# A change to a kernel

A Trainium2 kernel in raw Bass. Each change is traced through the code before it is run; then its result is given, and at the end why.

## The inputs

From the reference program:

~~~python
kernel_name = 'mk_gnn_resnorm_d4_gnn_r8_f93c7e'
~~~

The reference program's inputs, by name, type and shape:

~~~text
x: float32 [6250, 128]
src: int32 [106250]
dst: int32 [106250]
edge_type_40: int32 [106250]
L0_gnn_rFeatures: float32 [40, 128]
L0_gnn_relation_weights: float32 [40, 128, 128]
L0_gnn_loop_weight: float32 [128, 128]
L1_gnn_W: float32 [128, 256]
L1_gnn_att_src: float32 [4, 64]
L1_gnn_att_dst: float32 [4, 64]
L1_gnn_bias: float32 [256]
L1_gnn_fc_w: float32 [256, 128]
L1_gnn_fc_b: float32 [128]
L2_gnn_W_proj: float32 [128, 128]
L2_gnn_score_src: float32 [1, 4, 32]
L2_gnn_score_tgt: float32 [1, 4, 32]
L2_gnn_W_skip: float32 [128, 128]
L2_gnn_bias: float32 [128]
~~~

## The kernel

This version passes the check below. Parts that the changes do not touch are left out, as marked.

~~~python
import concourse.bass as bass
from concourse import mybir
from contextlib import ExitStack
fp32 = mybir.dt.float32
bf16 = mybir.dt.bfloat16
i32 = mybir.dt.int32
u8 = mybir.dt.uint8
ALU = mybir.AluOpType
ACT = mybir.ActivationFunctionType
AX = mybir.AxisListType
DVE_ENGINE = [mybir.EngineType.DVE]
PE_ENGINE = [mybir.EngineType.PE]
P = 128
D = 128
# ... lines 15 to 17 left out
HEADS = 4
F1 = 64
F2 = 32
CAPS, CD = 8, 16
ROUTINGS = 6
NT = -(-N // P)
NTP = NT + 1
# ... lines 25 to 40 left out
BIG = 1e30
def sweep(eng, stages, tiles=None, count=NQ, straight=False):
# ... lines 43 to 48 left out
    first, last = 2, (count - 4) // RING
    for k in range(-4, first * RING):
        peeled(k)
    def turn(i):
        if tiles is not None:
            tiles.load(i * RING + tiles.offset, RING)
        for s in range(RING):
            for off, fn in stages:
                fn(i * RING + (s + off), (s + off) % RING)
# ... lines 58 to 65 left out
def gnn_resnorm_kernel(nc, x_in, src_in, dst_in, type_in, rfeat, relw, loopw,
# ... lines 67 to 69 left out
    with ctx:
        def sb(name, shape, dt, where=ctx):
            return where.enter_context(nc.sbuf_tensor(name, shape, dt))
        def sem(name, where=None):
            if where is None:
                return ctx.enter_context(nc.semaphore(name))
            where.sems.append(nc.alloc_semaphore(name))
            return where.sems[-1]
# ... lines 78 to 87 left out
        ps = ctx.enter_context(nc.psum_tensor("ps", [P, 8, 512], fp32))
        y_tab = nc.dram_tensor("y_tab", [NP * R, D], fp32, kind="Internal").ap()
        t1_tab = nc.dram_tensor("t1_tab", [NP, HEADS * F1 + HEADS + SPLIT_W], fp32, kind="Internal").ap()
        t2_tab = nc.dram_tensor("t2_tab", [NP, HEADS * F2 + HEADS], fp32, kind="Internal").ap()
# ... lines 92 to 97 left out
        x_sb = sb("x_sb", [P, NTP, D], fp32)
        ident = sb("ident", [P, P], fp32)
# ... lines 100 to 107 left out
        early = ctx.enter_context(ExitStack())
        y_row = sb("y_row", [P, NCH], i32, early)
        dl_f = sb("dl_f", [P, NCH], fp32, early)
        with Phase() as ph:
# ... lines 112 to 202 left out
                    def link(ins):
                        n[0] += 1
                        ins.then_inc(s_v, 1)
                        dve.wait_ge(s_v, n[0])
# ... lines 207 to 401 left out
            UN = 4
            GROUPS = NTP * GRP // UN
# ... lines 404 to 437 left out
                def _(pool):
                    for j in range(EJ):
                        nc.gpsimd.indirect_dma_start(
                            out=rec_tab, out_offset=bass.IndirectOffsetOnAxis(ap=row_i[:, j:j + 1], axis=0),
                            in_=pay[:, j, :], in_offset=None).then_inc(s_sc, 16)
                    pool.wait_ge(s_sc, 16 * EJ)
# ... lines 444 to 466 left out
        with Phase() as ph:
# ... lines 468 to 475 left out
            with nc.Block() as block:
                @block.sync
                def _(sp):
                    sp.dma_start(rec[:], rec_tab[0:SLOTS, :].rearrange("(p c) w -> p c w", p=P)).then_inc(s_r, 16)
                    sp.wait_ge(s_d, BL)
                    for b in range(BL):
                        rows = min(P, NCH - b * P)
                        sp.dma_start(dl_tab[b * P:b * P + rows, :], dl_t[0:rows, b, :]).then_inc(s_o, 16)
                    sp.wait_ge(s_o, 16 * BL)
                @block.vector
                def _(dve):
# ... lines 487 to 491 left out
                    for b in range(BL):
                        rows = min(P, NCH - b * P)
                        dve.wait_ge(s_t, b + 1)
                        v.tensor_copy(dl_t[0:rows, b, :], ps[0:rows, b, 0:P]).then_inc(s_d, 1)
                    dve.wait_ge(s_c, 3)
                @block.tensor
                def _(pe):
                    pe.wait_ge(s_c, 1)
                    for b in range(BL):
                        rows = min(P, NCH - b * P)
                        nc.tensor.transpose(ps[0:rows, b, 0:P], dl_f[:, b * P:b * P + rows], ident[:])\
                          .then_inc(s_t, 1)
# ... lines 504 to 546 left out
                q, c = at
                return self.sets[q // RING][q % RING * CQ + c]
        def keep_warm(bank, n):
            for _ in range(n):
                nc.tensor.matmul(ps[:, bank, :], ident_b[:], ident_b[:].unsqueeze(1).broadcast_to([P, 4, P]),
                                 start=True, stop=True)
        def hot_quad(q, out_ap, op=ALU.is_equal):
# ... lines 554 to 625 stand in the diff
            var = sb(f"var_{name}", [P, NTP], fp32, ph)
            std = sb(f"std_{name}", [P, NTP], fp32, ph)
            s_cen = sem(f"centred_{name}", ph)
            s_sq = sem(f"squared_{name}", ph)
            s_var = sem(f"variances_{name}", ph)
            s_std = sem(f"deviations_{name}", ph)
            def dve_part(dve, link):
                v = nc.vector
                link(v.tensor_reduce(mean[:], x_sb[:], AX.X, ALU.add))
                link(v.tensor_scalar(mean[:], mean[:], 1.0 / D, None, ALU.mult))
                v.tensor_tensor(x_sb[:], x_sb[:], mean[:].unsqueeze(2).broadcast_to([P, NTP, D]),
                                ALU.subtract).then_inc(s_cen, 1)
                dve.wait_ge(s_sq, 1)
                link(v.tensor_reduce(var[:], sq[:], AX.X, ALU.add))
                v.tensor_scalar(var[:], var[:], 1.0 / D, 1e-5, ALU.mult, ALU.add).then_inc(s_var, 1)
                dve.wait_ge(s_std, 1)
                link(v.reciprocal(std[:], std[:]))
                link(v.tensor_tensor(x_sb[:], x_sb[:], std[:].unsqueeze(2).broadcast_to([P, NTP, D]), ALU.mult))
            def act_part(act):
                act.wait_ge(s_cen, 1)
                nc.scalar.activation(sq[:], x_sb[:], ACT.Square).then_inc(s_sq, 1)
                act.wait_ge(s_var, 1)
                nc.scalar.activation(std[:], var[:], ACT.Sqrt).then_inc(s_std, 1)
            return dve_part, act_part
        def linker(dve, s, base=0):
            count = [0]
            def link(ins):
                count[0] += 1
                ins.then_inc(s, 1)
                dve.wait_ge(s, base + count[0])
            return link
        acc0 = ctx.enter_context(ExitStack())
        acc = sb("acc", [P, NTP, HEADS * F1 + HEADS], fp32, acc0)
        with Phase() as ph:
            W = D + 1
# ... lines 661 to 672 left out
            with nc.Block() as block:
                @block.sync
                def _(sp):
                    def targets(q, s):
                        if not isinstance(q, int) or q >= RING:
                            sp.wait_ge(s_byt, (q - RING) * 2 + 1)
                        sp.dma_start(dl_b[:, s, :], dl_tab.rearrange("(q c) e -> q (c e)", c=CQ)[bass.ds(q, 1), :]
                                     .broadcast_to([P, CQ * P])).then_inc(s_dl[s], 16)
                    def keep_bytes(q, s):
# ... lines 682 to 684 left out
                        sp.dma_start(hb_tab[:, bass.ds(q * CQ, CQ), :], bytes_0[:, s]).then_inc(s_bst[s], 16)
# ... lines 686 to 689 left out
                def _(pool):
                    pool.wait_ge(s_ini, 2)
                    gather = gather_quads(pool, y_tab, y_row, ring, s_gath, s_sum, D)
                    sweep(pool, [(0, gather)], straight=True)
                @block.vector
                def _(dve):
                    nc.vector.memset(acc[:], 0.0).then_inc(s_ini, 1)
# ... lines 697 to 710 left out
                    tiles = TilesAhead(DVE_ENGINE)
# ... lines 712 to 721 left out
                    sweep(dve, [(1, hot), (0, add), (0, hot_bytes),
                                (0, tiles.ahead)], straight=True)
                @block.tensor
                def _(pe):
                    def total(q, s):
                        pe.wait_ge(s_hot, q + 1)
                        pe.wait_ge(s_gath[s], gathered(q, s))
                        if not isinstance(q, int) or q >= 2:
                            pe.wait_ge(s_acc, (q - 1) * CQ)
                        for c in range(CQ):
                            last = nc.tensor.matmul(ps[:, (s % 2) * CQ + c, 0:W], hots[:, s, c, :], ring[:, s, c, :],
# ... lines 733 to 782 stand in the diff
            link(v.tensor_tensor(rest, exact, parts(0), ALU.subtract))
# ... lines 784 to 864 stand in the diff
            HP = 3 * HEADS
            with Phase() as ph:
                ring = sb(f"ring_{name}", [P, RING, CQ, RW], fp32, ph)
                others = sb(f"others_{name}", [P, RING, CQ, P], bf16, ph)
                parts = sb(f"slot_parts_{name}", [P, RING, CQ * HP], bf16, ph)
                lines = sb(f"lines_{name}", [CQ * HP, RING, P], bf16, ph)
                place_no = sb(f"place_no_{name}", [CQ * HP, CQ * HEADS], fp32, ph)
# ... lines 872 to 878 left out
                s_l = sem(f"arithmetic_{name}", ph)
# ... lines 880 to 888 left out
                def turned(s):
                    return ps[0:CQ * HP, 4 + s % 2, 0:P // 2].bitcast(bf16)
# ... lines 891 to 1014 left out
                def _(act):
                    act.wait_ge(s_m, 1)
                    nc.scalar.activation(own[:], own[:], ACT.Exp).then_inc(s_g, 1)
        def attend_pairs(name, f, t_tab, keep_tab, exp_n, own):
            hf = HEADS * f
            W = hf + HEADS
# ... lines 1021 to 1023 left out
            OC = 2 * OP
# ... lines 1025 to 1141 left out
                        def add(g, a):
                            dve.wait_ge(s_sum, g * OP + a + 1)
                            if g or a:
                                dve.wait_ge(s_acc, g * OP + a)
                            t = acc[:, bass.ds(tiles[g % 4 * OP + a], 1), 0:W].rearrange("p t w -> p (t w)")
                            v.tensor_tensor(t, ps[:, a, 0:W], t, ALU.add).then_inc(s_acc, 1)
# ... lines 1148 to 1228 left out
        def attend_batches(name, f, t_tab, a_dst, last_neg, top_neg):
            hf = HEADS * f
            W = hf + HEADS
            HW = 3 * HEADS
            BC = 16
            NB = NCH // BC
            ZR, HR, WR, NR = 3, 3, 2, 4
            GROUPS = ((0, 3), (3, 6), (6, 9), (9, 12), (12, 14), (14, 16))
            NG = len(GROUPS)
            with Phase() as ph:
# ... lines 1239 to 1284 left out
                with nc.Block() as block:
                    @block.sync
                    def _(sp):
                        for b in range(NB):
                            if b >= HR:
                                sp.wait_ge(s_hot, b - HR + 1)
                            sp.dma_start(hb[:, b % HR], hb_tab[:, b * BC:(b + 1) * BC, :]).then_inc(s_hb[b % HR], 16)
# ... lines 1292 to 1383 left out
                    def _(act):
# ... lines 1385 to 1389 left out
                        def shift(b):
# ... lines 1391 to 1398 left out
                            nc.scalar.activation(msg[:, b % WR, :, hf:W], low[:, b % WR], ACT.Exp,
                                                 bias=neg[:, s:s + 1]).then_inc(s_e, 1)
# ... lines 1401 to 1412 left out
                    def _(pe):
                        tiles = TilesAhead(PE_ENGINE)
                        pe.wait_ge(s_ini, 1)
                        def expand(b):
# ... lines 1417 to 1420 left out
                            for c in range(BC):
                                at = b * BC + c
                                last = nc.tensor.matmul(
# ... lines 1424 to 1426 left out
                            last.then_inc(s_exp, 1)
                        def lanes(b):
                            pe.wait_ge(s_lt, b + 1)
                            nc.tensor.transpose(lane_row(b), lane_top[:, b % NR, :], ident[:]).then_inc(s_row, 1)
                        def spread_top(b):
                            pe.wait_ge(s_rt, b + 1)
                            nc.tensor.matmul(spread(b), one_row[:], run_top[0:1, b % NR:b % NR + 1], start=True, stop=True)\
                              .then_inc(s_bc, 1)
                        def totals(b):
                            pe.wait_ge(s_hot, b + 1)
                            for n, (c0, c1) in enumerate(GROUPS):
# ... lines 1438 to 1443 left out
                                for c in range(c0, c1):
                                    last = nc.tensor.matmul(sums(c), hots[:, b % WR, c, :], msg[:, b % WR, c, :],
                                                            start=True, stop=True)
                                last.then_inc(s_sum, 1)
                        for b in range(-2, NB):
# ... lines 1449 to 1453 left out
                            if b + 2 < NB:
                                expand(b + 2)
                                if b + 3 < NB:
                                    tiles.load(b + 3)
        with Phase() as l1:
            a_src = sb("a_src1", [P, NTP, HEADS], fp32, l1)
            a_dst = sb("a_dst1", [P, NTP, HEADS], fp32, l1)
            most = sb("most1", [P, NTP, HEADS], fp32, l1)
# ... lines 1462 to 1517 stand in the diff
                s_l = sem(f"arithmetic_{name}", ph)
                with nc.Block() as block:
                    @block.vector
                    def _(dve):
                        ln_dve(dve, linker(dve, s_l))
# ... lines 1523 to 1557 stand in the diff
                        link(v.tensor_scalar(den[:], den[:], 1e-16, None, ALU.add))
                        link(v.reciprocal(den[:], den[:]))
                        link(v.tensor_tensor(den[:], den[:], rf, ALU.mult))
                        a = acc[:, :, 0:D]
                        link(v.tensor_tensor(a.rearrange("p t (h f) -> p t h f", f=F2),
# ... lines 1563 to 1569 stand in the diff
                        dve.wait_ge(s_ex, 1)
                        link(v.scalar_tensor_tensor(out=x_sb[:], in0=low[:], scalar=-1.0, in1=x_sb[:],
                                                    op0=ALU.add, op1=ALU.add))
                    @block.scalar
                    def _(act):
                        nc.scalar.activation(last_neg[:], last_neg[:], ACT.Exp, bias=top_neg[:, 0:1], scale=-1.0)\
                          .then_inc(s_rf, 1)
                        act.wait_ge(s_low, 1)
                        nc.scalar.activation(low[:], low[:], ACT.Exp).then_inc(s_ex, 1)
        normalize_block("ln2")
        acc0.close()
        early.close()
        with Phase() as l3:
# ... lines 1583 to 1587 left out
            def capsule_norm(dve, link, src, dst, s_from, s_to, base):
# ... lines 1589 to 1591 left out
                nc.vector.nop().then_inc(s_from, 1)
# ... lines 1593 to 1598 left out
            with Phase() as ph:
                s_l = sem("arithmetic_u0", ph)
# ... lines 1601 to 1604 left out
                with nc.Block() as block:
                    @block.vector
                    def _(dve):
                        v = nc.vector
                        link = linker(dve, s_l)
                        capsule_norm(dve, link, x_sb, unit, s_f, s_t, 0)
                        v.nop().then_inc(s_u, 1)
                    @block.scalar
                    def _(act):
                        nc.scalar.activation(u[:], x_sb[:], ACT.Square).then_inc(s_t, 1)
                        act.wait_ge(s_f, 1)
                        nc.scalar.activation(nrm[:], nrm[:], ACT.Sqrt).then_inc(s_t, 1)
                    @block.sync
                    def _(sp):
                        sp.wait_ge(s_u, 1)
                        sp.dma_start(x3_tab.rearrange("(t p) d -> p t d", p=P), unit[:]).then_inc(s_o, 16)
                        sp.wait_ge(s_o, 16)
            def first_round(name):
                OC = 8
                NO = NCH // OC
                ZR, WR = 5, 2
                with Phase() as ph:
                    z = sb(f"z_{name}", [P, ZR, OC, D], fp32, ph)
                    hb = sb(f"hot_bytes_{name}", [P, ZR, OC, 2 * P], u8, ph)
                    wide = sb(f"wide_{name}", [P, WR, OC, P], fp32, ph)
# ... lines 1630 to 1832 left out
            def later_rounds(name, rounds):
                OP = 4
                NO = NPAIR // OP
                OC = 2 * OP
# ... lines 1837 to 2098 left out
                    def _(dve):
                        link = linker(dve, s_l)
                        link(nc.vector.tensor_tensor(x_sb[:], x_sb[:], u[:], ALU.add))
                        ln_dve(dve, link)
                        nc.vector.nop().then_inc(s_x, 1)
                    @block.scalar
                    def _(act):
                        ln_act(act)
                    @block.sync
                    def _(sp):
                        sp.wait_ge(s_x, 1)
                        sp.dma_start(out[0:(NT - 1) * P, :].rearrange("(t p) d -> p t d", p=P),
                                     x_sb[:, 0:NT - 1, :]).then_inc(s_o, 16)
                        sp.dma_start(out[(NT - 1) * P:N, :], x_sb[0:LAST, NT - 1, :]).then_inc(s_o, 16)
                        sp.wait_ge(s_o, 32)
# ... lines 2114 to 2131 left out
~~~

## The check

Each version is built for the chip and then run in the instruction-level simulator with its race detector on. The run must end, and the outputs must be finite and agree with the reference within bounds. A version can fail by a data race, a semaphore race, a deadlock, NaN or inf, wrong values, a read of memory that it has not written, or a refusal by the build. The simulator fills memory that was never written with NaN and refuses most reads of bytes that still belong to an earlier tile. The race detector takes semaphore waits and drains, with what follows from them, as order. Queue order serves between TensorE's matmuls and transposes, except in the row-tile case below; on another engine it does not order a compute instruction's write after an earlier compute instruction's read, whatever the distance. It also counts as data races, when nothing orders them, two engines on one PSUM bank and 32-partition quadrant, reads included; two matmuls from different row tiles of one tiling mode into one bank and quadrant; and two Pool instructions in which different Q7 cores both read or both write the same 16 partitions, the cores being counted from each operand's start partition. A wait on an engine's compute instruction covers its earlier compute instructions. Most reads of SBUF or PSUM bytes last written under another tensor's name are refused, padding included.

## Change 1, to the kernel above

~~~diff
--- before.py
+++ after.py
@@ -554,72 +554,6 @@
             return nc.vector.tensor_tensor(
                 out_ap, lane[:].unsqueeze(1).broadcast_to([P, CQ, P]),
                 dl_f[:, bass.ds(q * CQ, CQ)].unsqueeze(2).broadcast_to([P, CQ, P]), op)
-        def project(name, ph, k, weights, width):
-            xs = sb(f"xs_{name}", [P, 2, k * P], fp32, ph)
-            xt = sb(f"xt_{name}", [P, 2, k * P], fp32, ph)
-            s_xs = sem(f"staged_{name}", ph)
-            s_tp = sem(f"transposed_{name}", ph)
-            s_xt = sem(f"stationary_{name}", ph)
-            s_mm = sem(f"product_{name}", ph)
-            s_ev = sem(f"product_read_{name}", ph)
-            def tiles(eng, body):
-                for t in range(2):
-                    body(t, t, True)
-                with eng.Fori(1, NTP // 2 - 1) as i:
-                    for s in range(2):
-                        body(2 * i + s, s, False)
-                for t in range(NTP - 2, NTP):
-                    body(t, t % 2, False)
-            def act_part(act, tile):
-                def stage(t, s, early):
-                    if not early:
-                        act.wait_ge(s_tp, t - 1)
-                    nc.scalar.activation(xs[:, s], tile(t), ACT.Copy).then_inc(s_xs, 1)
-                tiles(act, stage)
-            def pe_part(pe):
-                def turn(t, s, early):
-                    pe.wait_ge(s_xs, t + 1)
-                    if not early:
-                        pe.wait_ge(s_xt, t - 1)
-                    for b in range(k):
-                        last = nc.tensor.transpose(ps[:, 4 + s, b * P:(b + 1) * P],
-                                                   xs[:, s, b * P:(b + 1) * P], ident[:])
-                    last.then_inc(s_tp, 1)
-                def product(t, s, early):
-                    pe.wait_ge(s_xt, t + 1)
-                    if not early:
-                        pe.wait_ge(s_ev, t - 1)
-                    for b in range(k):
-                        last = nc.tensor.matmul(ps[:, s, 0:width], xt[:, s, b * P:(b + 1) * P],
-                                                weights[:, b, :], start=b == 0, stop=b == k - 1)
-                    last.then_inc(s_mm, 1)
-                def step(t, s, early):
-                    product(t, s, early)
-                    if not isinstance(t, int) or t + 2 < NTP:
-                        turn(t + 2, s, False)
-                turn(0, 0, True)
-                turn(1, 1, True)
-                tiles(pe, step)
-            def dve_part(dve, read, ready=None):
-                def copy(t, s, early):
-                    dve.wait_ge(s_tp, t + 1)
-                    if not early:
-                        dve.wait_ge(s_mm, t - 1)
-                    nc.vector.tensor_copy(xt[:, s], ps[:, 4 + s, 0:k * P]).then_inc(s_xt, 1)
-                def step(t, s, early):
-                    dve.wait_ge(s_mm, t + 1)
-                    if ready is not None and not early:
-                        ready(t, s)
-                    read(t, s).then_inc(s_ev, 1)
-                    if not isinstance(t, int) or t + 2 < NTP:
-                        copy(t + 2, s, False)
-                copy(0, 0, True)
-                copy(1, 1, True)
-                tiles(dve, step)
-                dve.wait_ge(s_ev, NTP)
-            return act_part, pe_part, dve_part
-        def tile_of(big):
-            return lambda t: big[:, bass.ds(t, 1), :].rearrange("p t d -> p (t d)")
         def normalizer(name, ph):
             sq = sb(f"sq_{name}", [P, NTP, D], fp32, ph)
             mean = sb(f"mean_{name}", [P, NTP], fp32, ph)
@@ -733,50 +667,6 @@
                                                     start=True, stop=True)
                         last.then_inc(s_sum, 1)
                     sweep(pe, [(0, total)], straight=True)
-        with Phase() as ph:
-            h0 = sb("h0", [P, NTP, D], fp32, ph)
-            wl = sb("wl", [P, 1, D], fp32, ph)
-            deg = sb("deg", [P, NTP], fp32, ph)
-            s_w = sem("loop_weight_in", ph)
-            s_l = sem("arithmetic_0", ph)
-            s_deg = sem("degrees_0", ph)
-            s_rt = sem("degree_roots_0", ph)
-            s_h = sem("h_ready_0", ph)
-            act_p, pe_p, dve_p = project("l0", ph, 1, wl, D)
-            ln_dve, ln_act = normalizer("l0", ph)
-            with nc.Block() as block:
-                @block.sync
-                def _(sp):
-                    sp.dma_start(wl[:, 0, :], loopw).then_inc(s_w, 16)
-                    sp.wait_ge(s_w, 16)
-                @block.vector
-                def _(dve):
-                    v = nc.vector
-                    link = linker(dve, s_l)
-                    v.tensor_scalar(deg[:], acc[:, :, D], 1.0, None, ALU.max).then_inc(s_deg, 1)
-                    dve.wait_ge(s_rt, 1)
-                    link(v.reciprocal(deg[:], deg[:]))
-                    v.tensor_tensor(h0[:], acc[:, :, 0:D], deg[:].unsqueeze(2).broadcast_to([P, NTP, D]),
-                                    ALU.mult).then_inc(s_h, 1)
-                    dve.wait_ge(s_h, 1)
-                    def read(t, s):
-                        a = acc[:, bass.ds(t, 1), 0:D].rearrange("p t d -> p (t d)")
-                        return v.tensor_tensor(a, ps[:, s, 0:D], tile_of(h0)(t), ALU.add)
-                    dve_p(dve, read)
-                    link(v.scalar_tensor_tensor(out=x_sb[:], in0=acc[:, :, 0:D], scalar=0.0, in1=x_sb[:],
-                                                op0=ALU.max, op1=ALU.add))
-                    ln_dve(dve, link)
-                @block.scalar
-                def _(act):
-                    act.wait_ge(s_deg, 1)
-                    nc.scalar.activation(deg[:], deg[:], ACT.Sqrt).then_inc(s_rt, 1)
-                    act.wait_ge(s_h, 1)
-                    act_p(act, tile_of(h0))
-                    ln_act(act)
-                @block.tensor
-                def _(pe):
-                    pe.wait_ge(s_w, 16)
-                    pe_p(pe)
         def split_bf16(link, exact, parts, rest):
             v = nc.vector
             link(v.tensor_copy(parts(0), exact))
@@ -784,81 +674,306 @@
             link(v.tensor_copy(parts(1), rest))
             link(v.tensor_tensor(rest, rest, parts(1), ALU.subtract))
             link(v.tensor_copy(parts(2), rest))
-        def attention_tables(name, ph, f, w_in, s_in, d_in, skip_in, t_tab, a_src, a_dst, skip, split):
+        PIECES = ((0, 16), (16, 32), (32, NTP))
+        FOURS = [(a, min(a + 4, NTP)) for a in range(0, NTP, 4)]
+        def piece_of(g):
+            return min(g // 4, 2)
+        def dense_layer(name, ph, first, k, f, fc_in, fc_b, h_b, w_in, s_in, d_in, skip_in, skip_b,
+                        t_tab, a_src, a_dst, skip):
             hf = HEADS * f
             wide = hf + 2 * HEADS + (D if skip_in is not None else 0)
-            wts = sb(f"wts_{name}", [P, 1, wide], fp32, ph)
+            NG = len(FOURS)
+            RS = 3
+            turn_a, made_a, turn_b = ((0, 1), (2, 3), (4, 5)) if first else ((0, 1, 2, 3), (4, 5), (6, 7))
+            made_b = (6, 7, 0, 1, 2, 3) if first else (0, 1, 2, 3, 4, 5)
+            feats = acc[:, :, 0:k * D]
+            st_a = sb(f"stationary_a_{name}", [P, 2, k, 4 * P], fp32, ph)
+            st_b = sb(f"stationary_b_{name}", [P, 2, 4 * P], fp32, ph)
+            fc = sb(f"fc_{name}", [P, k, D], fp32, ph)
+            wts = sb(f"wts_{name}", [P, wide], fp32, ph)
             att = sb(f"att_{name}", [P, 2, hf], fp32, ph)
-            prod = sb(f"attw_{name}", [P, 2, hf], fp32, ph)
-            rows = sb(f"rows_{name}", [P, 2, hf + HEADS], fp32, ph)
-            if split:
+            attw = sb(f"attw_{name}", [P, 2, hf], fp32, ph)
+            rows = sb(f"rows_{name}", [P, RS, 4, hf + 2 * HEADS], fp32, ph)
+            sq = sb(f"sq_{name}", [P, NTP, D], fp32, ph)
+            mean = sb(f"mean_{name}", [P, NTP], fp32, ph)
+            var = sb(f"var_{name}", [P, NTP], fp32, ph)
+            std = sb(f"std_{name}", [P, NTP], fp32, ph)
+            den = sb(f"den_{name}", [P, NTP, 1 if first else HEADS], fp32, ph)
+            if first:
                 parts = sb(f"parts_{name}", [P, NTP, 3, HEADS], bf16, ph)
                 rest = sb(f"parts_rest_{name}", [P, NTP, HEADS], fp32, ph)
-            s_w = sem(f"weights_in_{name}", ph)
+            else:
+                fcb_b = sb(f"fcb_b_{name}", [P, D], fp32, ph)
+                h_col = sb(f"h_col_{name}", [P, k], fp32, ph)
+                skip_bb = sb(f"skip_bb_{name}", [P, D], fp32, ph)
+            s_fc = sem(f"first_weights_in_{name}", ph)
+            s_w = sem(f"table_weights_in_{name}", ph)
             s_l = sem(f"arithmetic_{name}", ph)
-            s_wt = sem(f"weights_ready_{name}", ph)
+            s_deg = sem(f"degrees_{name}", ph)
+            s_rt = sem(f"degree_roots_{name}", ph)
+            s_wr = sem(f"first_weights_ready_{name}", ph)
+            s_wt = sem(f"table_weights_ready_{name}", ph)
+            s_h = sem(f"features_ready_{name}", ph)
+            s_ta = sem(f"features_turned_{name}", ph)
+            s_sa = sem(f"features_stationary_{name}", ph)
+            s_ma = sem(f"products_made_{name}", ph)
+            s_c = sem(f"products_added_{name}", ph)
+            s_cen = sem(f"centred_{name}", ph)
+            s_sq = sem(f"squared_{name}", ph)
+            s_var = sem(f"variances_{name}", ph)
+            s_std = sem(f"deviations_{name}", ph)
+            s_nrm = sem(f"normalized_{name}", ph)
+            s_tb = sem(f"x_turned_{name}", ph)
+            s_sb = sem(f"x_stationary_{name}", ph)
+            s_mb = sem(f"rows_made_{name}", ph)
+            s_ev = sem(f"rows_read_{name}", ph)
             s_rows = sem(f"rows_ready_{name}", ph)
-            s_all = sem(f"all_tiles_{name}", ph)
-            s_st = [sem(f"rows_stored_even_{name}", ph), sem(f"rows_stored_odd_{name}", ph)]
-            s_as = sem(f"scores_stored_{name}", ph)
-            act_p, pe_p, dve_p = project(name, ph, 1, wts, wide)
-            tab = t_tab.rearrange("(t p) w -> t p w", p=P)
+            s_as = sem(f"scores_copied_{name}", ph)
+            s_all = sem(f"score_parts_ready_{name}", ph)
+            s_ps = sem(f"score_parts_stored_{name}", ph)
+            s_st = [sem(f"rows_stored_{name}_{n}", ph) for n in range(RS)]
+            tab = t_tab.rearrange("(t p) w -> p t w", p=P)
             with nc.Block() as block:
                 @block.sync
                 def _(sp):
-                    sp.dma_start(wts[:, 0, 0:hf], w_in).then_inc(s_w, 16)
+                    sp.dma_start(fc[:], fc_in.rearrange("(k d) n -> d k n", d=P)).then_inc(s_fc, 16)
+                    if not first:
+                        for n in range(k):
+                            sp.dma_start(h_col[:, n:n + 1], h_b[n * P:(n + 1) * P].rearrange("(d o) -> d o", o=1))\
+                              .then_inc(s_fc, 16)
+                        sp.dma_start(fcb_b[:], fc_b.unsqueeze(0).broadcast_to([P, D])).then_inc(s_fc, 16)
+                    sp.dma_start(wts[:, 0:hf], w_in).then_inc(s_w, 16)
                     sp.dma_start(att[:, 0, :], s_in.unsqueeze(0).broadcast_to([P, hf])).then_inc(s_w, 16)
                     sp.dma_start(att[:, 1, :], d_in.unsqueeze(0).broadcast_to([P, hf])).then_inc(s_w, 16)
                     if skip_in is not None:
-                        sp.dma_start(wts[:, 0, hf + 2 * HEADS:wide], skip_in).then_inc(s_w, 16)
-                    with sp.Fori(0, NTP // 2) as i:
-                        for s in range(2):
-                            sp.wait_ge(s_rows, 2 * i + (s + 1))
-                            sp.dma_start(tab[bass.ds(2 * i + s, 1), :, 0:hf + HEADS].rearrange("t p w -> (t p) w"),
-                                         rows[:, s, :]).then_inc(s_st[s], 16)
-                    if split:
+                        sp.dma_start(wts[:, hf + 2 * HEADS:wide], skip_in).then_inc(s_w, 16)
+                        sp.dma_start(skip_bb[:], skip_b.unsqueeze(0).broadcast_to([P, D])).then_inc(s_w, 16)
+                    for g, (a, b) in enumerate(FOURS):
+                        sp.wait_ge(s_rows, b)
+                        sp.dma_start(tab[:, a:b, 0:hf + HEADS], rows[:, g % RS, 0:b - a, 0:hf + HEADS])\
+                          .then_inc(s_st[g % RS], 16)
+                    if first:
                         sp.wait_ge(s_all, 1)
                         sp.dma_start(t_tab[:, hf + HEADS:].rearrange("(t p) w -> p t w", p=P),
-                                     parts[:].rearrange("p t k h -> p t (k h)").bitcast(fp32)).then_inc(s_as, 16)
-                        sp.wait_ge(s_as, 16)
-                    for s in range(2):
-                        sp.wait_ge(s_st[s], 16 * (NTP // 2))
+                                     parts[:].rearrange("p t k h -> p t (k h)").bitcast(fp32)).then_inc(s_ps, 16)
+                        sp.wait_ge(s_ps, 16)
+                    for r in range(RS):
+                        sp.wait_ge(s_st[r], 16 * len(range(r, NG, RS)))
                 @block.vector
                 def _(dve):
                     v = nc.vector
                     link = linker(dve, s_l)
-                    dve.wait_ge(s_w, 48 if skip_in is None else 64)
-                    link(v.tensor_tensor(prod[:], att[:], wts[:, 0:1, 0:hf].broadcast_to([P, 2, hf]), ALU.mult))
-                    v.tensor_reduce(wts[:, 0, hf:hf + 2 * HEADS],
-                                    prod[:].rearrange("p a (h f) -> p (a h) f", f=f), AX.X, ALU.add)\
-                     .then_inc(s_wt, 1)
-                    def free(t, s):
-                        dve.wait_ge(s_st[s], t // 2 * 16 if isinstance(t, int) else (t - s) * 8)
-                    def read(t, s):
-                        if not split and isinstance(t, int) and t == NT:
-                            v.memset(rows[:, s, hf:hf + HEADS], -BIG)
-                            v.tensor_copy(rows[:, s, 0:hf], ps[:, s, 0:hf]).then_inc(s_rows, 1)
+                    if first:
+                        v.tensor_scalar(den[:, :, 0], acc[:, :, D], 1.0, None, ALU.max).then_inc(s_deg, 1)
+                        dve.wait_ge(s_fc, 16)
+                        v.tensor_tensor(fc[:, 0, :], fc[:, 0, :], ident[:], ALU.add).then_inc(s_wr, 1)
+                        dve.wait_ge(s_rt, 1)
+                        link(v.reciprocal(den[:], den[:]))
+                    else:
+                        link(v.reciprocal(den[:], acc[:, :, k * D:k * D + HEADS]))
+                    for a, b in PIECES:
+                        if first:
+                            v.tensor_tensor(feats[:, a:b, :], acc[:, a:b, 0:D],
+                                            den[:, a:b, :].broadcast_to([P, b - a, D]), ALU.mult).then_inc(s_h, 1)
                         else:
-                            v.tensor_copy(rows[:, s, :], ps[:, s, 0:hf + HEADS]).then_inc(s_rows, 1)
-                        if split:
-                            v.tensor_copy(a_src[:, bass.ds(t, 1), :].rearrange("p t h -> p (t h)"),
-                                          ps[:, s, hf:hf + HEADS])
-                        if skip is not None:
-                            v.tensor_copy(skip[:, bass.ds(t, 1), :].rearrange("p t h -> p (t h)"),
-                                          ps[:, s, hf + 2 * HEADS:wide])
-                        return v.tensor_copy(a_dst[:, bass.ds(t, 1), :].rearrange("p t h -> p (t h)"),
-                                             ps[:, s, hf + HEADS:hf + 2 * HEADS])
-                    dve_p(dve, read, free)
-                    if split:
-                        split_bf16(link, a_src[:], lambda k: parts[:, :, k, :], rest[:])
+                            v.tensor_tensor(feats[:, a:b, :].rearrange("p t (h f) -> p t h f", h=HEADS),
+                                            acc[:, a:b, 0:k * D].rearrange("p t (h f) -> p t h f", h=HEADS),
+                                            den[:, a:b, :].unsqueeze(3).broadcast_to([P, b - a, HEADS, k * D // HEADS]),
+                                            ALU.mult).then_inc(s_h, 1)
+                    if not first:
+                        dve.wait_ge(s_fc, 64)
+                        link(v.tensor_tensor(x_sb[:], x_sb[:], fcb_b[:].unsqueeze(1).broadcast_to([P, NTP, D]), ALU.add))
+                    dve.wait_ge(s_w, 48 if skip_in is None else 80)
+                    link(v.tensor_tensor(attw[:], att[:], wts[:, 0:hf].unsqueeze(1).broadcast_to([P, 2, hf]), ALU.mult))
+                    v.tensor_reduce(wts[:, hf:hf + 2 * HEADS], attw[:].rearrange("p a (h f) -> p (a h) f", f=f),
+                                    AX.X, ALU.add).then_inc(s_wt, 1)
+                    def add(g):
+                        a, b = FOURS[g]
+                        dve.wait_ge(s_ma, g + 1)
+                        made = ps[:, made_a[g % 2], 0:(b - a) * D].rearrange("p (t d) -> p t d", d=D)
+                        if first:
+                            v.scalar_tensor_tensor(out=x_sb[:, a:b, :], in0=made, scalar=0.0, in1=x_sb[:, a:b, :],
+                                                   op0=ALU.max, op1=ALU.add).then_inc(s_c, 1)
+                        else:
+                            v.tensor_tensor(x_sb[:, a:b, :], made, x_sb[:, a:b, :], ALU.add).then_inc(s_c, 1)
+                    def centre(p):
+                        a, b = PIECES[p]
+                        dve.wait_ge(s_c, NG if p == 2 else 4 * p + 4)
+                        link(v.tensor_reduce(mean[:, a:b], x_sb[:, a:b, :], AX.X, ALU.add))
+                        link(v.tensor_scalar(mean[:, a:b], mean[:, a:b], 1.0 / D, None, ALU.mult))
+                        v.tensor_tensor(x_sb[:, a:b, :], x_sb[:, a:b, :],
+                                        mean[:, a:b].unsqueeze(2).broadcast_to([P, b - a, D]), ALU.subtract)\
+                         .then_inc(s_cen, 1)
+                    def variance(p):
+                        a, b = PIECES[p]
+                        dve.wait_ge(s_sq, p + 1)
+                        link(v.tensor_reduce(var[:, a:b], sq[:, a:b, :], AX.X, ALU.add))
+                        v.tensor_scalar(var[:, a:b], var[:, a:b], 1.0 / D, 1e-5, ALU.mult, ALU.add).then_inc(s_var, 1)
+                    def scale(p):
+                        a, b = PIECES[p]
+                        dve.wait_ge(s_std, p + 1)
+                        link(v.reciprocal(std[:, a:b], std[:, a:b]))
+                        dve.wait_ge(s_cen, p + 1)
+                        v.tensor_tensor(x_sb[:, a:b, :], x_sb[:, a:b, :],
+                                        std[:, a:b].unsqueeze(2).broadcast_to([P, b - a, D]), ALU.mult)\
+                         .then_inc(s_nrm, 1)
+                    def read(g):
+                        a, b = FOURS[g]
+                        r = g % RS
+                        if g >= RS:
+                            dve.wait_ge(s_st[r], 16 * (g // RS))
+                            dve.wait_ge(s_as, g - RS + 1)
+                        for t in range(a, b):
+                            made = ps[:, made_b[t % 6], :]
+                            dve.wait_ge(s_mb, t + 1)
+                            if skip is not None:
+                                v.tensor_tensor(skip[:, t, :], made[:, hf + 2 * HEADS:wide], skip_bb[:], ALU.add)
+                            if t == NT and not first:
+                                v.memset(rows[:, r, t - a, hf:hf + HEADS], -BIG)
+                                v.tensor_copy(rows[:, r, t - a, hf + HEADS:], made[:, hf + HEADS:hf + 2 * HEADS])
+                                v.tensor_copy(rows[:, r, t - a, 0:hf], made[:, 0:hf]).then_inc(s_rows, 1)
+                            else:
+                                v.tensor_copy(rows[:, r, t - a, :], made[:, 0:hf + 2 * HEADS]).then_inc(s_rows, 1)
+                            v.nop().then_inc(s_ev, 1)
+                    for g in range(4):
+                        add(g)
+                    centre(0)
+                    for g in range(4, 8):
+                        add(g)
+                    variance(0)
+                    centre(1)
+                    scale(0)
+                    for g in range(8, NG):
+                        add(g)
+                    variance(1)
+                    centre(2)
+                    scale(1)
+                    read(0)
+                    variance(2)
+                    read(1)
+                    scale(2)
+                    for g in range(2, NG):
+                        read(g)
+                    dve.wait_ge(s_nrm, 3)
+                    if first:
+                        dve.wait_ge(s_as, NG)
+                        split_bf16(link, a_src[:], lambda n: parts[:, :, n, :], rest[:])
                         v.nop().then_inc(s_all, 1)
+                @block.gpsimd
+                def _(pool):
+                    for g, (a, b) in enumerate(FOURS):
+                        pool.wait_ge(s_rows, b)
+                        if first:
+                            nc.gpsimd.tensor_copy(a_src[:, a:b, :], rows[:, g % RS, 0:b - a, hf:hf + HEADS])
+                        nc.gpsimd.tensor_copy(a_dst[:, a:b, :], rows[:, g % RS, 0:b - a, hf + HEADS:])\
+                          .then_inc(s_as, 1)
                 @block.scalar
                 def _(act):
-                    act_p(act, tile_of(x_sb))
+                    def turned(g):
+                        a, b = FOURS[g]
+                        act.wait_ge(s_ta, g + 1)
+                        if g >= 2:
+                            act.wait_ge(s_ma, g - 1)
+                        for n in range(k):
+                            out_ap = st_a[:, g % 2, n, 0:(b - a) * P]
+                            in_ap = ps[:, turn_a[g % 2 * k + n], 0:(b - a) * P]
+                            if first:
+                                nc.scalar.activation(out_ap, in_ap, ACT.Copy).then_inc(s_sa, 1)
+                            else:
+                                nc.scalar.activation(out_ap, in_ap, ACT.Relu, bias=h_col[:, n:n + 1]).then_inc(s_sa, 1)
+                    def square(p):
+                        a, b = PIECES[p]
+                        act.wait_ge(s_cen, p + 1)
+                        nc.scalar.activation(sq[:, a:b, :], x_sb[:, a:b, :], ACT.Square).then_inc(s_sq, 1)
+                    def root(p):
+                        a, b = PIECES[p]
+                        act.wait_ge(s_var, p + 1)
+                        nc.scalar.activation(std[:, a:b], var[:, a:b], ACT.Sqrt).then_inc(s_std, 1)
+                    def x_turned(g):
+                        a, b = FOURS[g]
+                        act.wait_ge(s_tb, g + 1)
+                        if g >= 2:
+                            act.wait_ge(s_mb, FOURS[g - 2][1])
+                        nc.scalar.activation(st_b[:, g % 2, 0:(b - a) * P], ps[:, turn_b[g % 2], 0:(b - a) * P], ACT.Copy)\
+                          .then_inc(s_sb, 1)
+                    if first:
+                        act.wait_ge(s_deg, 1)
+                        nc.scalar.activation(den[:], den[:], ACT.Sqrt).then_inc(s_rt, 1)
+                    else:
+                        act.wait_ge(s_fc, 64)
+                    for g in range(8):
+                        turned(g)
+                    square(0)
+                    turned(8)
+                    root(0)
+                    turned(9)
+                    turned(10)
+                    square(1)
+                    turned(11)
+                    turned(12)
+                    root(1)
+                    square(2)
+                    x_turned(0)
+                    x_turned(1)
+                    root(2)
+                    for g in range(2, NG):
+                        x_turned(g)
                 @block.tensor
                 def _(pe):
+                    def turn(g):
+                        a, b = FOURS[g]
+                        pe.wait_ge(s_h, piece_of(g) + 1)
+                        if g >= 2:
+                            pe.wait_ge(s_sa, k * (g - 1))
+                        for n in range(k):
+                            for t in range(a, b):
+                                last = nc.tensor.transpose(ps[:, turn_a[g % 2 * k + n], (t - a) * P:(t - a + 1) * P],
+                                                           feats[:, t, n * P:(n + 1) * P], ident[:])
+                        last.then_inc(s_ta, 1)
+                    def product(g):
+                        a, b = FOURS[g]
+                        pe.wait_ge(s_sa, k * (g + 1))
+                        if g >= 2:
+                            pe.wait_ge(s_c, g - 1)
+                        for t in range(a, b):
+                            for n in range(k):
+                                last = nc.tensor.matmul(ps[:, made_a[g % 2], (t - a) * D:(t - a + 1) * D],
+                                                        st_a[:, g % 2, n, (t - a) * P:(t - a + 1) * P], fc[:, n, :],
+                                                        start=n == 0, stop=n == k - 1)
+                        last.then_inc(s_ma, 1)
+                    def x_turn(g):
+                        a, b = FOURS[g]
+                        pe.wait_ge(s_nrm, piece_of(g) + 1)
+                        if g >= 2:
+                            pe.wait_ge(s_sb, g - 1)
+                        for t in range(a, b):
+                            last = nc.tensor.transpose(ps[:, turn_b[g % 2], (t - a) * P:(t - a + 1) * P],
+                                                       x_sb[:, t, :], ident[:])
+                        last.then_inc(s_tb, 1)
+                    def row(g):
+                        a, b = FOURS[g]
+                        pe.wait_ge(s_sb, g + 1)
+                        for t in range(a, b):
+                            if t >= 6:
+                                pe.wait_ge(s_ev, t - 5)
+                            nc.tensor.matmul(ps[:, made_b[t % 6], 0:wide], st_b[:, g % 2, (t - a) * P:(t - a + 1) * P],
+                                             wts[:], start=True, stop=True).then_inc(s_mb, 1)
+                    if first:
+                        pe.wait_ge(s_wr, 1)
+                    else:
+                        pe.wait_ge(s_fc, 64)
+                    turn(0)
+                    for g in range(NG):
+                        if g + 1 < NG:
+                            turn(g + 1)
+                        product(g)
+                    x_turn(0)
                     pe.wait_ge(s_wt, 1)
-                    pe_p(pe)
+                    pe.wait_ge(s_c, NG)
+                    for g in range(NG):
+                        if g + 1 < NG:
+                            x_turn(g + 1)
+                        row(g)
         def source_maximum(name, f, t_tab, keep_tab, most):
             W = HEADS * f + HEADS
             RW = W + SPLIT_W
@@ -1462,56 +1577,12 @@
             own = sb("own1", [P, NTP, HEADS], fp32, l1)
             exp_n = sb("exp_n1", [P, NTP, 3, 2 * HEADS], bf16, l1)
             with Phase() as ph:
-                attention_tables("t1", ph, F1, w1, att_s.rearrange("h f -> (h f)"), att_d.rearrange("h f -> (h f)"),
-                                 None, t1_tab, a_src, a_dst, None, True)
+                dense_layer("d1", ph, True, 1, F1, loopw, None, None, w1, att_s.rearrange("h f -> (h f)"),
+                            att_d.rearrange("h f -> (h f)"), None, None, t1_tab, a_src, a_dst, None)
             source_maximum("m1", F1, t1_tab, k1_tab, most)
             with Phase() as ph:
                 target_rows("n1", ph, a_src, a_dst, most, exp_n, own)
             attend_pairs("e1", F1, t1_tab, k1_tab, exp_n, own)
-        with Phase() as ph:
-            HF = HEADS * F1
-            g1 = sb("g1", [P, NTP, HF], fp32, ph)
-            wf = sb("wf", [P, 2, D], fp32, ph)
-            b_b = sb("b1_b", [P, HF], fp32, ph)
-            fb_b = sb("fb_b", [P, D], fp32, ph)
-            den = sb("den1", [P, NTP, HEADS], fp32, ph)
-            s_w = sem("fc_in", ph)
-            s_l = sem("arithmetic_f1", ph)
-            s_g = sem("g_ready", ph)
-            s_b = sem("bias_added_1", ph)
-            act_p, pe_p, dve_p = project("f1", ph, 2, wf, D)
-            with nc.Block() as block:
-                @block.sync
-                def _(sp):
-                    sp.dma_start(wf[:], fcw.rearrange("(k d) n -> d k n", d=P)).then_inc(s_w, 16)
-                    sp.dma_start(b_b[:], bias1.unsqueeze(0).broadcast_to([P, HF])).then_inc(s_w, 16)
-                    sp.dma_start(fb_b[:], fcb.unsqueeze(0).broadcast_to([P, D])).then_inc(s_w, 16)
-                    sp.wait_ge(s_w, 48)
-                @block.vector
-                def _(dve):
-                    v = nc.vector
-                    link = linker(dve, s_l)
-                    dve.wait_ge(s_w, 48)
-                    link(v.reciprocal(den[:], acc[:, :, HF:HF + HEADS]))
-                    link(v.tensor_tensor(g1[:].rearrange("p t (h f) -> p t h f", f=F1),
-                                         acc[:, :, 0:HF].rearrange("p t (h f) -> p t h f", f=F1),
-                                         den[:].unsqueeze(3).broadcast_to([P, NTP, HEADS, F1]), ALU.mult))
-                    link(v.tensor_tensor(g1[:], g1[:], b_b[:].unsqueeze(1).broadcast_to([P, NTP, HF]), ALU.add))
-                    v.tensor_scalar(g1[:], g1[:], 0.0, None, ALU.max).then_inc(s_g, 1)
-                    v.tensor_tensor(x_sb[:], x_sb[:], fb_b[:].unsqueeze(1).broadcast_to([P, NTP, D]), ALU.add)\
-                     .then_inc(s_b, 1)
-                    dve.wait_ge(s_b, 1)
-                    def read(t, s):
-                        return v.tensor_tensor(tile_of(x_sb)(t), ps[:, s, 0:D], tile_of(x_sb)(t), ALU.add)
-                    dve_p(dve, read)
-                @block.scalar
-                def _(act):
-                    act.wait_ge(s_g, 1)
-                    act_p(act, tile_of(g1))
-                @block.tensor
-                def _(pe):
-                    pe.wait_ge(s_w, 48)
-                    pe_p(pe)
         def normalize_block(name):
             with Phase() as ph:
                 ln_dve, ln_act = normalizer(name, ph)
@@ -1523,35 +1594,27 @@
                     @block.scalar
                     def _(act):
                         ln_act(act)
-        normalize_block("ln1")
         with Phase() as l2:
             a_dst = sb("a_dst2", [P, NTP, HEADS], fp32, l2)
             last_neg = sb("last_neg2", [P, NTP], fp32, l2)
             top_neg = sb("top_neg2", [P, 1], fp32, l2)
             skip = sb("skip2", [P, NTP, D], fp32, l2)
             with Phase() as ph:
-                attention_tables("t2", ph, F2, wproj, sc_s.rearrange("a h f -> (a h f)"),
-                                 sc_t.rearrange("a h f -> (a h f)"), wskip, t2_tab, None, a_dst, skip, False)
+                dense_layer("d2", ph, False, 2, F2, fcw, fcb, bias1, wproj, sc_s.rearrange("a h f -> (a h f)"),
+                            sc_t.rearrange("a h f -> (a h f)"), wskip, bias2, t2_tab, None, a_dst, skip)
             attend_batches("e2", F2, t2_tab, a_dst, last_neg, top_neg)
             with Phase() as ph:
-                b_b = sb("b2_b", [P, D], fp32, ph)
                 low = sb("low2", [P, NTP, D], fp32, ph)
                 den = sb("den2", [P, NTP, HEADS], fp32, ph)
-                s_w = sem("bias2_in", ph)
                 s_l = sem("arithmetic_f2", ph)
                 s_low = sem("negatives_2", ph)
                 s_rf = sem("reference_maxima_2", ph)
                 s_ex = sem("exponentials_f2", ph)
                 with nc.Block() as block:
-                    @block.sync
-                    def _(sp):
-                        sp.dma_start(b_b[:], bias2.unsqueeze(0).broadcast_to([P, D])).then_inc(s_w, 16)
-                        sp.wait_ge(s_w, 16)
                     @block.vector
                     def _(dve):
                         v = nc.vector
                         link = linker(dve, s_l)
-                        dve.wait_ge(s_w, 16)
                         dve.wait_ge(s_rf, 1)
                         rf = last_neg[:].unsqueeze(2).broadcast_to([P, NTP, HEADS])
                         link(v.tensor_tensor(den[:], acc[:, :, D:D + HEADS], rf, ALU.mult))
@@ -1563,7 +1626,6 @@
                                              a.rearrange("p t (h f) -> p t h f", f=F2),
                                              den[:].unsqueeze(3).broadcast_to([P, NTP, HEADS, F2]), ALU.mult))
                         link(v.tensor_tensor(a, a, skip[:], ALU.add))
-                        link(v.tensor_tensor(a, a, b_b[:].unsqueeze(1).broadcast_to([P, NTP, D]), ALU.add))
                         v.tensor_scalar(low[:], a, 0.0, None, ALU.min).then_inc(s_low, 1)
                         link(v.scalar_tensor_tensor(out=x_sb[:], in0=a, scalar=0.0, in1=x_sb[:],
                                                     op0=ALU.max, op1=ALU.add))
~~~

### Trace

1. The hunks in order.
 - `project` and `tile_of` go, with their per-tile semaphores and PSUM banks 0, 1, 4, 5.
 - The layer-0 block goes (h0, wl, deg and its normalization).
 - `attention_tables` becomes `dense_layer`, with new st_a, st_b, fc, wts, rows (3 slots of 4 tiles), sq, mean, var, std, den, about 25 semaphores, all eight PSUM banks, and a Pool program.
 - The first call is now `dense_layer("d1", True, k=1)`, and the f1 block goes.
 - `normalize_block("ln1")` goes. The second call is `dense_layer("d2", False, k=2)`, and `b2_b` moves into `skip_bb`.

2. Sizes. ACT calls `turned(0)` to `turned(12)` by number, so NG must be 13. The old `Fori(0, NTP // 2)` with two tiles a turn needs an even NTP, so it is 50 or 52. The line with N is left out. `piece_of(g)` gives 0 for g 0..3 (tiles 0..15), 1 for g 4..7 and 2 from g 8, matching PIECES. The count is consistent.

3. Inputs. In d1, s_fc gets 16 and DVE waits 16. In d2 it gets fc 16, two h_col 32 and fcb_b 16, so 64, which PE, ACT and DVE all wait for. s_w gets 48 in d1; in d2 it gets wts, two att, skip weights and skip_bb, so 80, and DVE waits 80. Each wait takes the full total, so no partial mixture of DMAs meets one.

4. Arithmetic. d1 uses `fc + ident`, so h0·(loopw + I) replaces h0·loopw + h0. `s_wr` orders that add before PE. In d2, relu(acc/den + bias1) is applied after the transpose with `bias=h_col[:, n:n + 1]`; features are then on partitions, so a [P,1] bias is the right form. bias2 is added to skip, which is later added to `a`. For k=2 each tile runs n=0 with start and n=1 without before the next tile's start; the Trainium skill's PSUM page says a start clears bits, not data, over the bank, so finished columns stay.

5. First half, slots. `turn(g)` writes turn_a after `s_sa >= k*(g-1)`: at g=2, k=2 that is 2, group 0's two ACT copies. `turned(2)` waits `s_ma >= 1`, so product(0) has left st_a slot 0. `product(2)` waits `s_c >= 1`, so add(0) has left the made_a bank. At g=12 the same waits read k·11, 11 and 11. Does an engine read a bank under PE writes? add(g) waits s_ma = g+1, posted by the group's last matmul, and turned(g) waits s_ta likewise. Closed.

6. Could the fixed DVE and ACT orders deadlock? DVE runs add 0..3, centre(0), add 4..7, variance(0). variance(0) needs square(0), which ACT runs after turned(7). turned(7) needs turn(7) and s_ma 6; product(5) needs s_c 4, which add(3) gives. Next, turned(8) needs s_ma 7; root(0) needs variance(0); scale(0) needs root(0). turned(10) needs s_ma 9, so product(8) with s_c 7, available. turned(12) needs turn(12), after product(10), which needs s_c 9 from add(8), after scale(0). square(1) needs centre(1), which precedes scale(0). No cycle so far.

7. Second half. read(0) needs row(0): x_turn(0) needs s_nrm 1 from scale(0); `s_c >= NG` follows the last add; x_turned(0) comes after root(1) and square(2), which need variance(1) and centre(2), both before read(0). read(1) needs row(1), which needs x_turn(2) (piece 0) and s_ev 1..2 from read(0). root(2) follows x_turned(1) and needs variance(2), placed before read(1). row(3) is preceded by x_turn(4), s_nrm 2, given by scale(1). row(7) is preceded by x_turn(8), s_nrm 3, given by scale(2) before read(2). No wait is unmet.

8. PSUM reuse between halves. In d1 made_b starts with 6, 7, then 0, 1, 2, 3. row(0) waits s_sb 1, an ACT instruction after every turned(), so banks 0, 1 are free; s_c 13 frees 2 and 3. In d2 made_b is 0..5: 0..3 are freed by s_sb, 4 and 5 by s_c. turn_b is disjoint from all of them. `wide` is 264 both times, under 512.

9. Row bank reuse: tile 6 waits s_ev 1, tile 49 waits 44, each meaning the tile six earlier was read. s_ev comes from `v.nop().then_inc(s_ev, 1)`, right after a tensor_copy from PSUM with no wait. Does that inc cover the copy? The Trainium skill's PSUM page warns that a nop's increment can fire while the earlier engine instruction is in flight, so on silicon this is doubtful. The check states that a wait on an engine's compute instruction covers its earlier compute instructions, and the nop is on the vector queue after the copy. By that rule the copy and the skip read precede the PE write. The suspicion closes under the stated check, with some doubt about nops.

10. rows. read(3) waits s_st[0] 16 and s_as 1, so store 0 and Pool group 0 are done; read(12) waits 64 and 10. SP stores after s_rows = b. Final waits are 5, 4 and 4 stores of 16, matching range(r, 13, 3). For t = NT in d2 a memset and two copies fill disjoint columns, and the last copy posts s_rows, covering the others. Pool reads SBUF only, from partition 0 on both sides, so every Q7 core keeps its own partitions.

11. x_sb. add writes it; centre waits s_c 4, 8 or 13; the reduce and mean steps are linked before the subtract. ACT squares after s_cen; scale writes after s_std, which follows s_var and hence s_sq, so the ACT read is over. scale also waits s_cen for its own read. feats is scaled in place, each piece by one instruction with identical input and output patterns, and acc's denominator column is read first. In d2 the fcb add is linked before the first add(g).

12. Block end. In d1 DVE waits `s_as, NG` before the split. In d2 nothing waits for Pool's last three a_dst groups inside the block; the highest wait is s_as 10 at read(12). a_dst is read in `attend_batches`. What a Block's exit orders is not in the printed lines, so this cannot be called a fault. DVE's last row work is covered by SP's wait on s_rows.

13. Space. d2 holds sq 25,600 bytes (NTP 50), st_a 8,192, st_b 4,096 and rows 6,528, while g1 at 51,200 is gone. The total cannot be formed; growth is modest. Whether a left-out line still calls `project` or `tile_of` is not shown.

14. Weighing. Counts, slots, banks and the interleaved order close. The riskiest new access is PE's write into made_b[t % 6] against DVE's read, closed by the `s_ev` wait under the check's covering rule; the unwaited d2 Pool tail comes second. Either, if it failed, would show as a data race. The forecast is a pass.

Verdict before the run: it passes the check (chance of passing: 62 in 100).

### Result

The version failed with a data race.

~~~text
PsumBankConflict: PSUM bank conflict (core 0): PE WRITE(ps) and the earlier DVE READ(ps) both use PSUM bank 6, partitions 0-31, and nothing orders them: the earlier instruction is DVE instruction #2283 and engine PE is only synchronized with DVE instructions through #2281.
Prior Instruction I-20589 : DVE TensorCopy wait:S[rows_made_d1]>=1 out=[dt.float32@rows_d1_set:[[3168, 128], [1, 264]]] in=[dt.float32@ps_set+3072:[[4096, 128], [1, 264]]]  update:S[rows_ready_d1]++1
Current Instruction I-21089 :  PE Matmult wait:S[rows_read_d1]>=1 out=[dt.float32@ps_set+3072:[[4096, 128], [1, 264]]] in=[dt.float32@wts_d1_set:[[264, 128], [1, 264]], dt.float32@stationary_b_d1_set+768:[[1024, 128], [1, 128]]] start_tensor_calc=True stop_tensor_calc=True tile_size=(128, 128) tile_position=(0, 0)  update:S[rows_made_d1]++1
~~~

## Trying a fix

PE's matmul into PSUM bank 6 (made_b slot 0, tile 6) waits for `s_ev` at 1, yet DVE copy #2283, which reads tile 0 there, is not covered: PE is synchronized only through #2281. The change posts `s_ev` from `v.nop()`, a sequencer instruction that does not wait for the copy to complete. Step 9 suspected this, then wrongly applied the covering rule to the nop. The release must come from the copy itself. Its `s_rows` increment already counts each tile once, so `s_rows >= t - 5` means that tile t - 6 was read, with earlier skip reads included. The other nop, for `s_all`, follows linked, waited operations and stays.

~~~diff
--- before.py
+++ after.py
@@ -727,5 +727,4 @@
             s_sb = sem(f"x_stationary_{name}", ph)
             s_mb = sem(f"rows_made_{name}", ph)
-            s_ev = sem(f"rows_read_{name}", ph)
             s_rows = sem(f"rows_ready_{name}", ph)
             s_as = sem(f"scores_copied_{name}", ph)
@@ -835,5 +834,4 @@
                             else:
                                 v.tensor_copy(rows[:, r, t - a, :], made[:, 0:hf + 2 * HEADS]).then_inc(s_rows, 1)
-                            v.nop().then_inc(s_ev, 1)
                     for g in range(4):
                         add(g)
@@ -956,5 +954,5 @@
                         for t in range(a, b):
                             if t >= 6:
-                                pe.wait_ge(s_ev, t - 5)
+                                pe.wait_ge(s_rows, t - 5)
                             nc.tensor.matmul(ps[:, made_b[t % 6], 0:wide], st_b[:, g % 2, (t - a) * P:(t - a + 1) * P],
                                              wts[:], start=True, stop=True).then_inc(s_mb, 1)
~~~

Both branches of `read` post `s_rows` once per tile, on the last copy out of the bank, so the counts are unchanged and the same wait covers tile NT and the d2 skip read. SP and Pool only wait on `s_rows`, so a third waiter takes nothing from them. No space is added and one semaphore goes. The remaining risks are a fault that this one hid, such as the d2 Pool tail, and the rounding of the merged weights. Chance of passing: 84 in 100.

The patched version passed the check.

The pass confirms that waiting for `s_rows`, posted by each tile's last copy, orders PE's writes after the DVE reads of the reused banks; the patched version was not run on a chip. The patch cures the fault: the counts stay the same, and one semaphore and one nop go. The highest count that PE waits for in `row` covers the reads through tile NT - 6, so none of these waits covers the read of tile NT itself, whose bank `row` does not write again. The release did not have to come from the copy itself: an increment on a drain behind it would also have served. The pass also shows no second fault behind this one in the check.

## Why change 1 failed

The Trainium skill's PSUM page gives the deciding rule: a nop is a sequencer instruction, whose increment waits only for earlier instructions to be dispatched, not completed.

Before the change, `project` released its bank with `read(t, s).then_inc(s_ev, 1)`, which put the increment on the last instruction that read it.

A chip is exposed too: the page says that an overlap of two engines on one bank and quadrant raises `PSUM_COLLISION`, and colliding reads mostly return wrong data. Whether the overlap would occur there was not tested.

The trace in hindsight. Step 9 cited the page's warning and then closed the suspicion with the check's rule that a wait on an engine's compute instruction covers its earlier compute instructions. It assumed that a nop counts as such an instruction. The page separates engine instructions from sequencer-only ones and calls a trailing nop's increment "**not** a completion signal", so the warning should have decided the step.

Step 14 repeated the error by naming the `s_ev` wait as what closes the riskiest access.

In step 8, the claim that d1's banks 2 and 3 are freed by the wait for `s_c` stands, because the adds carry that increment themselves.

Step 12's concern, Pool's last `a_dst` copies in d2, is left untouched in the patched version, which passed, so it was no fault to the check.

To carry over. When a change hands memory from one engine to another, check that the increment sits on the engine instruction that last uses the memory, on a later engine instruction of the same queue, or on a drain; one on a nop issued after it, with no wait or drain between, proves dispatch, not completion.
